# A change to a kernel

A Trainium2 kernel in raw Bass. Each change is traced through the code before it is run; then its result is given, and at the end why.

## The inputs

The reference program's inputs, by name, type and shape:

~~~text
x: float32 [100000, 48]
src: int32 [25000]
dst: int32 [25000]
edge_attr_40: float32 [25000, 40]
edge_weight: float32 [25000]
node_type_119: int32 [100000]
node_vec: float32 [100000]
L0_gnn_W1: float32 [48, 40]
L0_gnn_b1: float32 [48]
L0_gnn_W2: float32 [48, 48]
L0_gnn_b2: float32 [48]
L0_gnn_emb: float32 [119, 32]
L0_gnn_adaptW: float32 [32, 32]
L0_gnn_gamma: float32 [48]
L0_gnn_beta: float32 [48]
~~~

## The kernel

This version passes the check below.

~~~python
from contextlib import ExitStack
import concourse.bass as bass
from concourse import mybir
ALU = mybir.AluOpType
ACT = mybir.ActivationFunctionType
BF16 = mybir.dt.bfloat16
F32 = mybir.dt.float32
I32 = mybir.dt.int32
AX_X = mybir.AxisListType.X
P = 128
N = 100000
H = 48
E = 25000
R_ATTR = 40
NZ = 119
G = 32
CUTOFF = 6.0
EPS = 1e-5
TOT_MIN = 1e-8
C = 4
EC = C * P
A = 2
B = C // A
NCH = -(-E // EC)
EPAD = NCH * EC
NT = NCH * C
RING = 4
PEEL = RING + 1
assert (NCH - PEEL) % RING == 0
W = H + 2
S = H + 1
TRASH = N
LOADS = 11
PAD_ROW = N + 2 * P
SUM_J = 784
SUM_ROWS = P * SUM_J
CLEAR_J = 28
CLEAR_REP = 1
assert SUM_ROWS > PAD_ROW and SUM_J % (CLEAR_J * CLEAR_REP) == 0
ZK = 4
ZR = ZK * P
ZW = -(-N // ZR)
NJ = N // P
REST = N - NJ * P
XJ = NJ + 1
CJ = 17
CA = 10
TRING = 4
NST = XJ // CJ
TPEEL = 6
assert (NST - TPEEL) % TRING == 0
ARENA = 14096
BK = 65
assert NST * CJ == XJ
XLOOP = (NCH - PEEL) * CJ
SET_PHASE = 10
SET_VTS = 39
SET_TOTAL = 45
TRAIL = 7
OA, OB, OC = 2, 10, 14
UA, UB = 14, 15
SPLIT = ((0, CA), (CA, CJ))
LAST = 6
def gnn_resnorm(nc, x, table, src_row, cols, src_col, weight, attr, z_rows, z_before, w1, b1, w2, emb_t, adapt_t,
                gamma, beta, out):
    sums = nc.dram_tensor("sums", (SUM_ROWS, S), F32, kind="Internal").ap()
    ctx = ExitStack()
    with ctx:
        def sb(name, shape, dt):
            return ctx.enter_context(nc.sbuf_tensor(name, shape, dt))
        def sem(name):
            return ctx.enter_context(nc.semaphore(name))
        def bank(name):
            return ctx.enter_context(nc.psum_tensor(name, [P, 512], F32))
        xc = sb("xc", [P, XJ, H], F32)
        arena = sb("arena", [P, ARENA], F32)
        at = [0]
        def carve(n, dt=F32, parts=P):
            size = n if dt != BF16 else -(-n // 2)
            at[0] += size
            assert at[0] <= ARENA
            a = arena[0:parts, at[0] - size:at[0]]
            return (a if dt == F32 else a.bitcast(dt))[:, 0:n]
        def carve3(j, k, dt=F32, parts=P):
            return carve(j * k, dt, parts).rearrange("p (j k) -> p j k", k=k)
        row = [carve(EC, I32) for _ in range(RING)]
        att = [carve(B * P, parts=A * R_ATTR) for _ in range(RING)]
        hid = carve(B * P, parts=A * H + 1)
        clear = carve(CLEAR_J * S)
        over = at[0]
        mask = [carve(2 * 3 * P) for _ in range(2)]
        end = at[0]
        at[0] = over
        wt, ph, tf = carve(NT), carve(NT), carve(NT)
        ti = carve(NT, I32)
        assert at[0] <= end
        at[0] = end
        over = at[0]
        above = [carve3(ZK, EC, BF16) for _ in range(2)]
        apart = carve(EC, BF16)
        onehot = carve(EC, BF16)
        gated = carve3(C, H)
        end = at[0]
        at[0] = over
        z_own, z_bef = carve3(ZK, ZW, I32), carve3(ZK, ZW, I32)
        assert at[0] <= end
        at[0] = end
        col = [carve(C, I32) for _ in range(RING)]
        tg = [carve3(C, W) for _ in range(RING)]
        idx = [carve(C, I32) for _ in range(RING)]
        zb = carve(C, BF16)
        msg = carve3(C, H)
        rhs = carve3(C, S)
        agg = [carve3(C, S) for _ in range(2)]
        wj_a, wb_a = carve(C), carve(C)
        cnt, moved, adapt, z2 = carve(C), carve(C), carve(C), carve(C)
        picked = carve3(C, NZ, BF16)
        found = carve3(C, ZW, BF16)
        msum = carve3(C, 1)
        xsum = carve3(2 * CJ, 1)
        srci = carve(NT, I32)
        srcf, trash, cw, zcol = carve(NT), carve(NT), carve(NT), carve(NT)
        zdiff = carve3(ZK, ZW, BF16)
        tri = carve(2 * P)
        ident = carve(P, BF16)
        lane = carve(1)
        flip = carve(ZK)
        edge = carve(ZK)
        types = carve(NZ)
        nodes = carve(ZW)
        w1s = carve(A * H, parts=A * R_ATTR)
        b1s = carve(1, parts=A * H)
        w2s = carve(A * H, parts=A * H + 1)
        embs, vts = carve(NZ, parts=G), carve(NZ, parts=G)
        adps = carve(G, parts=G)
        pair = [carve(NZ, BF16, parts=NZ) for _ in range(3)]
        prest = carve(NZ, parts=NZ)
        edge_end = at[0]
        at[0] = 0
        agg_t = [carve3(CJ, S) for _ in range(TRING)]
        y_t = [carve3(CJ, H) for _ in range(TRING)]
        z_t = [carve3(CJ, H) for _ in range(TRING)]
        sq1 = carve3(CJ, H)
        sq2 = carve3(CJ, H)
        gam = sb("gam", [P, 1, H], F32)
        bet = sb("bet", [P, 1, H], F32)
        bsum = sb("bsum", [P, 1, 1], F32)
        eps = sb("eps", [P, 1], F32)
        identf = sb("identf", [P, P], F32)
        mean_w = sb("mean_w", [P, P], F32)
        ones = sb("ones", [BK, P], BF16)
        bet_k = sb("bet_k", [BK, 1, H], BF16)
        rm = sb("rm", [P, CJ, 1], F32)
        rt = [sb(f"rt{n}", [P, CJ, 1], F32) for n in range(2)]
        ss = [sb(f"ss{n}", [P, CJ, 1], F32) for n in range(2)]
        sd = [sb(f"sd{n}", [P, CJ, 1], F32) for n in range(2)]
        rs1 = [sb(f"rs1_{n}", [P, CJ, 1], F32) for n in range(2)]
        rs2 = [sb(f"rs2_{n}", [P, CJ, 1], F32) for n in range(TRING)]
        bet_part = sb("bet_part", [P, 1, H], BF16)
        vsum = [sb(f"vsum{n}", [P, CJ, 1], F32) for n in range(2)]
        ps = [ctx.enter_context(nc.psum_tensor(f"ps{n}", [P, 2, 512], F32)) for n in range(4)]
        p_type, p_hid = ps[0][:, 0, :], ps[0][:, 1, :]
        p_gate, p_pair = ps[1][:, 0, :], ps[1][:, 1, :]
        p_agg = ps[2][:, 0, :]
        p_look = [ps[3][:, n, :] for n in range(2)]
        p_z = ps
        s_w = sem("s_w")
        s_x = sem("s_x")
        s_xp = [sem(f"s_xp{r}") for r in range(RING)]
        s_clear = sem("s_clear")
        s_zero = sem("s_zero")
        s_col = [sem(f"s_col{r}") for r in range(RING)]
        s_row = [sem(f"s_row{r}") for r in range(RING)]
        s_tg = [sem(f"s_tg{r}") for r in range(RING)]
        s_sc = sem("s_sc")
        s_pool = sem("s_pool")
        s_pe = sem("s_pe")
        s_cst = sem("s_cst")
        s_xpad = sem("s_xpad")
        s_set = sem("s_set")
        s_vt = sem("s_vt")
        s_pair0 = sem("s_pair0")
        s_sin = sem("s_sin")
        s_ab = sem("s_ab")
        s_apart = sem("s_apart")
        s_look = sem("s_look")
        s_found = sem("s_found")
        s_zb = sem("s_zb")
        s_bc = sem("s_bc")
        s_oh = sem("s_oh")
        s_aa = sem("s_aa")
        s_ad = sem("s_ad")
        s_g1 = sem("s_g1")
        s_si = sem("s_si")
        s_g2 = sem("s_g2")
        s_wj = sem("s_wj")
        s_wb = sem("s_wb")
        s_gp = sem("s_gp")
        s_mask = sem("s_mask")
        s_moved = sem("s_moved")
        s_idx = sem("s_idx")
        s_m1 = sem("s_m1")
        s_m2 = sem("s_m2")
        s_msg = sem("s_msg")
        s_ag = sem("s_ag")
        s_ev = sem("s_ev")
        s_xs = sem("s_xs")
        s_xd = sem("s_xd")
        s_agg = [sem(f"s_agg{q}") for q in range(TRING)]
        s_out = [sem(f"s_out{q}") for q in range(TRING)]
        s_rm, s_rt, s_t, s_y, s_q1, s_s1, s_d1, s_r1, s_u, s_v, s_vs, s_pv, s_z, s_q2, s_s2, s_d2, s_r2, s_o, s_op, s_ua, s_ud = (
            sem(n) for n in ("s_rm", "s_rt", "s_t", "s_y", "s_q1", "s_s1", "s_d1", "s_r1", "s_u", "s_v", "s_vs",
                             "s_pv", "s_z", "s_q2", "s_s2", "s_d2", "s_r2", "s_o", "s_op",
                             "s_ua", "s_ud"))
        block = ctx.enter_context(nc.Block())
        def chunks(eng, body, start=PEEL, end=NCH):
            for c in range(start):
                body(c, c)
            assert start >= PEEL - 1 and (end - start) % RING == 0
            with eng.Fori(0, (end - start) // RING) as i:
                for k in range(RING):
                    body(i * RING + (start + k), start + k)
        def nth(c, first, ring, each):
            if isinstance(c, int):
                return (c // ring + 1) * each
            return (c - first % ring) * (each // ring) + each
        def row_z(q, a, b):
            n = int(a >= CA)
            return p_z[q][:, n, (a - n * CA) * H:(b - n * CA) * H].rearrange("p (j k) -> p j k", k=H)
        def turns(eng, body):
            for n in range(TPEEL):
                body(n, n, lambda lag, n=n: n >= lag)
            with eng.Fori(0, (NST - TPEEL) // TRING) as i:
                for k in range(TRING):
                    body(i * TRING + (TPEEL + k), TPEEL + k, lambda lag: True)
            for n in range(NST, NST + LAST):
                body(n, n, lambda lag, n=n: n - lag < NST)
        @block.sync
        def _(sp):
            x_v = x[0:NJ * P, :].rearrange("(p j) c -> p j c", p=P)
            for r in range(TRING):
                sp.sem_inc(s_out[r], 16)
            def load(m, f, ahead=True):
                if ahead:
                    r = f % RING
                    if f >= RING:
                        sp.wait_ge(s_tg[r], nth(m, f, RING, 64) - 64)
                    sp.dma_start(col[r][:, :], cols[bass.ds(m, 1)].rearrange("a p k -> (a p) k")).then_inc(s_col[r], 16)
                if f >= 1:
                    c, r = m - 1, (f - 1) % RING
                    if f > RING:
                        sp.wait_ge(s_mask, c - (RING - 1))
                        sp.wait_ge(s_ab, c - (RING - 1))
                        sp.wait_ge(s_g1, c - (RING - 1))
                    sp.dma_start(row[r][:, :], src_row[bass.ds(c, 1), :].partition_broadcast(P).rearrange("p a k -> p (a k)")).then_inc(s_row[r], 16)
                    sp.dma_start(att[r], attr[bass.ds(c, 1)].rearrange("a r k -> (a r) k")).then_inc(s_row[r], 16)
                if ahead and f >= PEEL:
                    lo = (m - PEEL) * CJ
                    sp.dma_start(xc[:, bass.ds(lo, CJ), :], x_v[:, bass.ds(lo, CJ), :]).then_inc(s_xp[f % RING], 16)
            chunks(sp, load)
            load(NCH, NCH, ahead=False)
            sp.wait_ge(s_xpad, 1)
            sp.dma_start(xc[:, XLOOP:NJ, :], x_v[:, XLOOP:NJ, :]).then_inc(s_x, 16)
            sp.dma_start(xc[0:REST, NJ, :], x[NJ * P:N, :]).then_inc(s_x, 16)
            sums_v = sums[0:NJ * P, :].rearrange("(p j) c -> p j c", p=P)
            out_v = out[0:NJ * P, :].rearrange("(p j) c -> p j c", p=P)
            sp.wait_ge(s_sc, NCH * 64)
            sp.wait_ge(s_gp, NCH)
            sp.wait_ge(s_ag, NCH)
            def fetch(k, f):
                q = f % TRING
                if f >= TRING:
                    sp.wait_ge(s_t, k - (TRING - 1))
                for a, b in ((0, CJ // 2), (CJ // 2, CJ)):
                    sp.dma_start(agg_t[q][:, a:b, :], sums_v[:, bass.ds(k * CJ + a, b - a), :]).then_inc(s_agg[q], 16)
            def store(k, f):
                sp.wait_ge(s_o, k + 1)
                sp.wait_ge(s_op, k + 1)
                sp.dma_start(out_v[:, bass.ds(k * CJ, CJ), :], z_t[f % TRING]).then_inc(s_out[f % TRING], 16)
            first = TRAIL + 2
            for k in range(first):
                fetch(k, k)
                if k >= TRAIL:
                    store(k - TRAIL, k - TRAIL)
            last = NST - 1
            assert (last - first) % TRING == 0
            with sp.Fori(0, (last - first) // TRING) as i:
                for k in range(TRING):
                    fetch(i * TRING + (first + k), first + k)
                    store(i * TRING + (first + k - TRAIL), first + k - TRAIL)
            q = last % TRING
            sp.wait_ge(s_t, last - (TRING - 1))
            sp.dma_start(agg_t[q][:, 0:CJ - 1, :], sums_v[:, last * CJ:NJ, :]).then_inc(s_agg[q], 16)
            sp.dma_start(agg_t[q][0:REST, CJ - 1, :], sums[NJ * P:N, :]).then_inc(s_agg[q], 16)
            for k in range(last - TRAIL, last):
                store(k, k)
            sp.wait_ge(s_o, NST)
            sp.wait_ge(s_op, NST)
            sp.dma_start(out_v[:, last * CJ:NJ, :], z_t[q][:, 0:CJ - 1, :]).then_inc(s_out[q], 16)
            sp.dma_start(out[NJ * P:N, :], z_t[q][0:REST, CJ - 1, :]).then_inc(s_out[q], 16)
            for r in range(TRING):
                sp.wait_ge(s_out[r], 16 * (1 + len(range(r, NST, TRING)) + (r == q)))
        @block.gpsimd
        def _(pool):
            nc.gpsimd.memset(clear, 0.0).then_inc(s_clear, 1)
            nc.gpsimd.memset(tri[:, :], 1.0).then_inc(s_cst, 1)
            nc.gpsimd.memset(ident[:, :], 0.0).then_inc(s_cst, 1)
            nc.gpsimd.iota(lane[:, :], [[0, 1]], base=0, channel_multiplier=-1,
                           allow_small_or_imprecise_dtypes=True).then_inc(s_cst, 1)
            nc.gpsimd.iota(types[:, :], [[2, NZ]], base=0, channel_multiplier=0,
                           allow_small_or_imprecise_dtypes=True).then_inc(s_cst, 1)
            nc.gpsimd.iota(trash[:, :].rearrange("p (g b) -> p g b", b=2), [[0, NT // 2], [P, 2]], base=TRASH,
                           channel_multiplier=1, allow_small_or_imprecise_dtypes=True).then_inc(s_cst, 1)
            nc.gpsimd.iota(nodes[:, :], [[1, ZW]], base=0, channel_multiplier=0,
                           allow_small_or_imprecise_dtypes=True).then_inc(s_cst, 1)
            nc.gpsimd.iota(edge[:, :], [[-P * ZW, ZK]], base=0, channel_multiplier=-ZW,
                           allow_small_or_imprecise_dtypes=True).then_inc(s_cst, 1)
            nc.gpsimd.memset(flip[:, :], -1.0).then_inc(s_cst, 1)
            nc.gpsimd.memset(identf[:, :], 0.0).then_inc(s_cst, 1)
            nc.gpsimd.memset(mean_w[:, :], 0.0).then_inc(s_cst, 1)
            nc.gpsimd.memset(ones[:, :], 1.0).then_inc(s_cst, 1)
            pool.wait_ge(s_cst, 11)
            nc.gpsimd.affine_select(out=identf[:, :], in_=identf[:, :], compare_op=ALU.not_equal, fill=1.0,
                                    base=0, pattern=[[-1, P]], channel_multiplier=1).then_inc(s_cst, 1)
            nc.gpsimd.affine_select(out=mean_w[:, :], in_=mean_w[:, :], compare_op=ALU.not_equal, fill=-1.0 / H,
                                    base=0, pattern=[[-1, P]], channel_multiplier=1).then_inc(s_cst, 1)
            nc.gpsimd.affine_select(out=flip[:, :], in_=flip[:, :], compare_op=ALU.not_equal, fill=1.0,
                                    base=0, pattern=[[P, ZK]], channel_multiplier=1).then_inc(s_cst, 1)
            nc.gpsimd.affine_select(out=tri[:, P:2 * P], in_=tri[:, P:2 * P], compare_op=ALU.is_ge, fill=0.0,
                                    base=0, pattern=[[-1, P]], channel_multiplier=1).then_inc(s_cst, 1)
            nc.gpsimd.affine_select(out=ident[:, :], in_=ident[:, :], compare_op=ALU.not_equal, fill=1.0,
                                    base=0, pattern=[[-1, P]], channel_multiplier=1).then_inc(s_cst, 1)
            def gather(c, f, ts):
                r = f % RING
                if 0 in ts:
                    pool.wait_ge(s_col[r], nth(c, f, RING, 16))
                    if f >= RING:
                        pool.wait_ge(s_msg, c - (RING - 1))
                pool.sem_inc(s_pool, 1)
                for t in ts:
                    pool.indirect_dma_start(tg[r][:, t, :], None, table, bass.IndirectOffsetOnAxis(
                        ap=col[r][:, t:t + 1], axis=0)).then_inc(s_tg[r], 16)
            def scatter(c, f, g):
                r, q = f % RING, f % 2
                if g == 0:
                    pool.wait_ge(s_ev, c + 1)
                    pool.wait_ge(s_idx, c + 1)
                if not (f == 0 and g == 0):
                    pool.wait_ge(s_sc, c * 64 + 32 * g)
                else:
                    pool.wait_ge(s_zero, 16 * (SUM_J // (CLEAR_J * CLEAR_REP)))
                pool.sem_inc(s_pool, 1)
                for t in (2 * g, 2 * g + 1):
                    pool.indirect_dma_start(sums, bass.IndirectOffsetOnAxis(ap=idx[r][:, t:t + 1], axis=0),
                                            agg[q][:, t, :], None, compute_op=ALU.add).then_inc(s_sc, 16)
            LAG = 4
            def turn(c, f):
                gather(c, f, (0, 1))
                if f >= LAG:
                    scatter(c - LAG, f - LAG, 0)
                gather(c, f, (2, 3))
                if f >= LAG:
                    scatter(c - LAG, f - LAG, 1)
            chunks(pool, turn)
            for c in range(NCH - LAG, NCH):
                scatter(c, c, 0)
                scatter(c, c, 1)
            def turn_t(n, f, on):
                if on(3):
                    k, q, h = n - 3, (f - 3) % TRING, (f - 3) % 2
                    pool.wait_ge(s_r1, k + 1)
                    nc.gpsimd.tensor_tensor(y_t[q][:, 0:UA, :], y_t[q][:, 0:UA, :], rs1[h][:, 0:UA, :].broadcast_to([P, UA, H]),
                                            ALU.mult).then_inc(s_u, 1)
                if on(1):
                    k, q, h = n - 1, (f - 1) % TRING, (f - 1) % 2
                    pool.wait_ge(s_rt, k + 1)
                    if f >= TRING + 1:
                        pool.wait_ge(s_vs, k - (TRING - 1))
                        pool.wait_ge(s_pv, k - (TRING - 1))
                    nc.gpsimd.tensor_tensor(y_t[q], agg_t[q][:, :, 0:H], rt[h][:, :, :].broadcast_to([P, CJ, H]),
                                            ALU.mult).then_inc(s_t, 1)
                if on(3):
                    k, q = n - 3, (f - 3) % TRING
                    pool.wait_ge(s_u, k + 1)
                    pool.wait_ge(s_ua, k + 1)
                    pool.wait_ge(s_ud, k + 1)
                    nc.gpsimd.tensor_tensor(y_t[q], y_t[q], gam[:, :, :].broadcast_to([P, CJ, H]), ALU.mult).then_inc(s_v, 1)
            turns(pool, turn_t)
        @block.scalar
        def _(act):
            big = CLEAR_J * CLEAR_REP
            zeros = clear.rearrange("p (a k) -> p a k", a=1).broadcast_to([P, CLEAR_REP, CLEAR_J * S])
            def zero(n):
                act.dma_start(sums.rearrange("(p j) c -> p (j c)", p=P)[:, n * big * S:(n + 1) * big * S].rearrange(
                    "p (a k) -> p a k", a=CLEAR_REP), zeros).then_inc(s_zero, 16)
            act.dma_start(srci[:, :], src_col).then_inc(s_w, 16)
            act.dma_start(wt[:, :], weight).then_inc(s_w, 16)
            act.wait_ge(s_clear, 1)
            for n in range(2):
                zero(n)
            act.dma_start(embs[:, :], emb_t).then_inc(s_w, 16)
            act.dma_start(adps[:, :], adapt_t).then_inc(s_w, 16)
            act.dma_start(z_own, z_rows).then_inc(s_w, 16)
            act.dma_start(z_bef, z_before).then_inc(s_w, 16)
            act.dma_start(w1s[:, :], w1).then_inc(s_w, 16)
            act.dma_start(b1s[:, :], b1).then_inc(s_w, 16)
            act.dma_start(w2s[:, :], w2).then_inc(s_w, 16)
            act.dma_start(gam[:, 0, :], gamma.partition_broadcast(P).rearrange("p a k -> p (a k)")).then_inc(s_w, 16)
            act.dma_start(bet[:, 0, :], beta.partition_broadcast(P).rearrange("p a k -> p (a k)")).then_inc(s_w, 16)
            for n in range(2, SUM_J // big):
                zero(n)
            act.wait_ge(s_set, SET_PHASE)
            nc.scalar.activation(tf[:, :], ph[:, :], ACT.Sin, scale=6.283185).then_inc(s_sin, 1)
            act.wait_ge(s_w, 16 * LOADS)
            act.wait_ge(s_set, SET_TOTAL)
            def compare(c, f, ks):
                if 0 in ks:
                    act.wait_ge(s_row[f % RING], nth(c, f, RING, 32))
                    if f >= 2:
                        act.wait_ge(s_look, 2 * (c - 1))
                for k in ks:
                    last = nc.scalar.activation(above[f % 2][:, k, :], row[f % RING], ACT.Sign, bias=edge[:, k:k + 1])
                if ZK - 1 in ks:
                    last.then_inc(s_ab, 1)
            def one_hot(c, f):
                act.wait_ge(s_bc, c + 1)
                nc.scalar.activation(apart, p_type[:, 0:EC], ACT.Abs, bias=lane).then_inc(s_apart, 1)
                act.wait_ge(s_apart, c + 1)
                if f >= 1:
                    act.wait_ge(s_aa, c)
                nc.scalar.activation(onehot, apart, ACT.Relu, scale=-1.0, bias=1.0).then_inc(s_oh, 1)
            def layer(c, f):
                act.wait_ge(s_g1, c + 1)
                if f >= 1:
                    act.wait_ge(s_g2, c)
                nc.scalar.activation(hid[0:A * H, :], p_hid[0:A * H, 0:B * P], ACT.Silu, bias=b1s).then_inc(s_si, 1)
            def gates(c, f):
                act.wait_ge(s_g2, c + 1)
                act.wait_ge(s_wb, c + 1)
                if f >= 1:
                    act.wait_ge(s_m1, c)
                for t in range(C):
                    last = nc.scalar.activation(gated[:, t, :], p_gate[:, t * H:(t + 1) * H], ACT.Identity,
                                                scale=wj_a[:, t:t + 1], bias=wb_a[:, t:t + 1])
                last.then_inc(s_gp, 1)
            def evacuate(c, f):
                act.wait_ge(s_ag, c + 1)
                if f >= 2:
                    act.wait_ge(s_sc, (c - 1) * 64)
                nc.scalar.activation(agg[f % 2], p_agg[:, 0:C * S].rearrange("p (t k) -> p t k", k=S),
                                     ACT.Copy).then_inc(s_ev, 1)
            def turn(c, f, more=True):
                if more:
                    compare(c + 1, f + 1, (0, 1))
                    one_hot(c + 1, f + 1)
                    layer(c + 1, f + 1)
                    compare(c + 1, f + 1, (2,))
                gates(c, f)
                if f >= 1:
                    evacuate(c - 1, f - 1)
                if more:
                    compare(c + 1, f + 1, (3,))
            compare(0, 0, range(ZK))
            one_hot(0, 0)
            layer(0, 0)
            chunks(act, turn, PEEL - 1, NCH - 1)
            turn(NCH - 1, NCH - 1, more=False)
            evacuate(NCH - 1, NCH - 1)
            def scaled(k, f, a, b):
                q = f % TRING
                for j in range(a, b):
                    last = nc.scalar.activation(z_t[q][:, j, :], row_z(q, j, j + 1)[:, 0, :], ACT.Copy, scale=rs2[q][:, j, :])
                return last
            def turn_t(n, f, on):
                if on(5):
                    k, q = n - 5, (f - 5) % TRING
                    act.wait_ge(s_z, k + 1)
                    if f >= 6:
                        act.wait_ge(s_s2, k)
                    for a, b in SPLIT:
                        last = nc.scalar.activation(sq2[:, a:b, :], row_z(q, a, b), ACT.Square)
                    last.then_inc(s_q2, 1)
                if on(6):
                    act.wait_ge(s_r2, n - 5)
                    scaled(n - 6, f - 6, 0, OA)
                if on(2):
                    k = n - 2
                    act.wait_ge(s_s1, k + 1)
                    if f >= 3:
                        act.wait_ge(s_r1, k)
                    nc.scalar.activation(sd[0][:, :, :], ss[0][:, :, :], ACT.Sqrt, scale=1.0 / H, bias=eps[:, :]).then_inc(s_d1, 1)
                if on(6):
                    scaled(n - 6, f - 6, OA, OB)
                if on(5):
                    k = n - 5
                    act.wait_ge(s_s2, k + 1)
                    if f >= 6:
                        act.wait_ge(s_r2, k)
                    nc.scalar.activation(sd[1][:, :, :], ss[1][:, :, :], ACT.Sqrt, scale=1.0 / H, bias=eps[:, :]).then_inc(s_d2, 1)
                if on(6):
                    act.wait_ge(s_op, n - 5)
                    scaled(n - 6, f - 6, OB, OC).then_inc(s_o, 1)
                if on(2):
                    k, q, h = n - 2, (f - 2) % TRING, (f - 2) % 2
                    act.wait_ge(s_r1, k + 1)
                    for j in range(UA, UB):
                        last = nc.scalar.activation(y_t[q][:, j, :], y_t[q][:, j, :], ACT.Copy, scale=rs1[h][:, j, :])
                    last.then_inc(s_ua, 1)
                if on(1):
                    k, q = n - 1, (f - 1) % TRING
                    act.wait_ge(s_y, k + 1)
                    if f >= 2:
                        act.wait_ge(s_s1, k)
                    nc.scalar.activation(sq1, y_t[q], ACT.Square).then_inc(s_q1, 1)
            turns(act, turn_t)
        @block.vector
        def _(dve):
            done = [0]
            def link(ins):
                done[0] += 1
                ins.then_inc(s_set, 1)
                dve.wait_ge(s_set, done[0])
            V = nc.vector
            V.memset(xc[:, NJ, :], 0.0).then_inc(s_xpad, 1)
            link(V.memset(eps[:, :], EPS))
            link(V.memset(hid, 1.0))
            dve.wait_ge(s_w, 16 * LOADS)
            link(V.tensor_scalar(ph[:, :], wt[:, :], 1.0 / (2 * CUTOFF), None, ALU.mult))
            link(V.tensor_copy(ti[:, :], ph[:, :]))
            link(V.tensor_copy(tf[:, :], ti[:, :]))
            link(V.scalar_tensor_tensor(ph[:, :], ph[:, :], 0.25, tf[:, :], ALU.add, ALU.subtract))
            link(V.tensor_scalar(tf[:, :], ph[:, :], 0.5, None, ALU.is_gt))
            link(V.tensor_tensor(ph[:, :], ph[:, :], tf[:, :], ALU.subtract))
            link(V.tensor_scalar(tf[:, :], ph[:, :], -0.5, None, ALU.is_lt))
            link(V.tensor_tensor(ph[:, :], ph[:, :], tf[:, :], ALU.add))
            assert done[0] == SET_PHASE
            link(V.tensor_copy(srcf[:, :], srci[:, :]))
            dve.wait_ge(s_cst, 16)
            dve.wait_ge(s_sin, 1)
            link(V.tensor_scalar(zcol[:, :], srcf[:, :], 1.0 / ZW, None, ALU.mult))
            link(V.tensor_copy(ti[:, :], zcol[:, :]))
            link(V.tensor_copy(ph[:, :], ti[:, :]))
            link(V.scalar_tensor_tensor(zcol[:, :], ph[:, :], -float(ZW), srcf[:, :], ALU.mult, ALU.add))
            link(V.tensor_scalar(ph[:, :], zcol[:, :], 0.0, float(ZW), ALU.is_lt, ALU.mult))
            link(V.tensor_tensor(zcol[:, :], zcol[:, :], ph[:, :], ALU.add))
            link(V.tensor_scalar(ph[:, :], zcol[:, :], float(ZW), float(ZW), ALU.is_ge, ALU.mult))
            link(V.tensor_tensor(zcol[:, :], zcol[:, :], ph[:, :], ALU.subtract))
            link(V.tensor_scalar(edge[:, :], edge[:, :], 0.5, None, ALU.add))
            for k in range(ZK):
                link(V.scalar_tensor_tensor(zdiff[:, k, :], z_bef[:, k, :], flip[:, k:k + 1], z_own[:, k, :], ALU.mult, ALU.add))
            link(V.tensor_tensor(trash[:, :], trash[:, :], srcf[:, :], ALU.subtract))
            link(V.reduce_sum(bsum[:, :, :], bet[:, :, :], axis=AX_X))
            link(V.scalar_tensor_tensor(bet[:, :, :], bsum[:, :, :].broadcast_to([P, 1, H]), -1.0 / H, bet[:, :, :], ALU.mult, ALU.add))
            link(V.memset(bet_k[:, :, :], 0.0))
            for n in range(3):
                link(V.tensor_copy(bet_part[:, :, :], bet[:, :, :]))
                link(V.tensor_copy(bet_k[32 * n:32 * n + 1, :, :], bet_part[32 * n:32 * n + 1, :, :]))
                if n < 2:
                    link(V.tensor_tensor(bet[:, :, :], bet[:, :, :], bet_part[:, :, :], ALU.subtract))
            link(V.tensor_scalar(tf[:, :], tf[:, :], 0.5, 0.5, ALU.mult, ALU.add))
            link(V.scalar_tensor_tensor(cw[:, :], wt[:, :], CUTOFF, tf[:, :], ALU.is_lt, ALU.mult))
            dve.wait_ge(s_vt, 1)
            link(V.tensor_copy(vts[:, :], p_hid[0:G, 0:NZ]))
            s_vts = done[0]
            dve.wait_ge(s_pair0, 1)
            link(V.tensor_copy(prest[:, :], p_pair[0:NZ, 0:NZ]))
            for n in range(3):
                link(V.tensor_copy(pair[n][:, :], prest[:, :]))
                if n < 2:
                    link(V.tensor_tensor(prest[:, :], prest[:, :], pair[n][:, :], ALU.subtract))
            assert done[0] == SET_TOTAL and s_vts == SET_VTS
            def partner(c, f):
                dve.wait_ge(s_tg[f % RING], nth(c, f, RING, 64))
                if f >= 1:
                    dve.wait_ge(s_bc, c)
                V.tensor_copy(zb, tg[f % RING][:, :, H + 1].bitcast(I32)).then_inc(s_zb, 1)
            def select(c, f, g):
                dve.wait_ge(s_look, c * 2 + (g + 1))
                for b in range(2):
                    t = 2 * g + b
                    last = V.scalar_tensor_tensor(found[:, t, :], nodes[:, :], zcol[:, bass.ds(c * C + t, 1)],
                                                  p_look[g][:, b * ZW:(b + 1) * ZW], ALU.is_equal, ALU.mult,
                                                  accum_out=z2[:, t:t + 1])
                last.then_inc(s_found, 1)
            def compare(c, f, g):
                q, r = f % 2, f % RING
                if g == 0:
                    dve.wait_ge(s_row[r], nth(c, f, RING, 32))
                    if f >= 2:
                        dve.wait_ge(s_ag, c - 1)
                    if f >= 1:
                        dve.wait_ge(s_moved, c)
                for b in range(2):
                    t = 2 * g + b
                    last = V.scalar_tensor_tensor(
                        mask[q][:, g * 3 * P + b * P:g * 3 * P + b * P + (b + 1) * P],
                        row[r][:, 2 * g * P:(2 * g + b + 1) * P], srcf[:, bass.ds(c * C + t, 1)],
                        tri[:, (1 - b) * P:2 * P], ALU.is_equal, ALU.mult, accum_out=cnt[:, t:t + 1])
                if g == 1:
                    last.then_inc(s_mask, 1)
            def chunk(c, f, more=True):
                r = f % RING
                if more:
                    partner(c + 1, f + 1)
                select(c, f, 0)
                compare(c, f, 0)
                select(c, f, 1)
                dve.wait_ge(s_aa, c + 1)
                dve.wait_ge(s_found, c * 2 + 2)
                for t in range(C):
                    last = V.scalar_tensor_tensor(picked[:, t, :], types[:, :], z2[:, t:t + 1],
                                                  p_pair[:, t * NZ:(t + 1) * NZ], ALU.is_equal, ALU.mult,
                                                  accum_out=adapt[:, t:t + 1])
                last.then_inc(s_ad, 1)
                if f >= 1:
                    dve.wait_ge(s_gp, c)
                V.tensor_tensor(wj_a[:, :], cw[:, bass.ds(c * C, C)], tg[r][:, :, H], ALU.mult).then_inc(s_wj, 1)
                dve.wait_ge(s_wj, c + 1)
                dve.wait_ge(s_ad, c + 1)
                V.tensor_tensor(wb_a[:, :], wj_a[:, :], adapt[:, :], ALU.mult).then_inc(s_wb, 1)
                piece = f >= PEEL - 1 and more
                if piece:
                    lo = (c - (PEEL - 1)) * CJ
                    dve.wait_ge(s_xp[(f + 1) % RING], (c - f) * (16 // RING) + 16)
                    V.reduce_sum(xsum[:, 0:CJ, :], xc[:, bass.ds(lo, CJ), :], axis=AX_X).then_inc(s_xs, 1)
                compare(c, f, 1)
                dve.wait_ge(s_mask, c + 1)
                V.scalar_tensor_tensor(moved[:, :], cnt[:, :], 1.5, trash[:, bass.ds(c * C, C)],
                                       ALU.is_gt, ALU.mult).then_inc(s_moved, 1)
                dve.wait_ge(s_gp, c + 1)
                V.tensor_tensor(msg[:, :, :], gated[:, :, :], tg[r][:, :, 0:H], ALU.mult).then_inc(s_m1, 1)
                dve.wait_ge(s_moved, c + 1)
                if f >= RING:
                    dve.wait_ge(s_sc, (c - (RING - 1)) * 64)
                V.tensor_tensor(idx[r][:, :], moved[:, :], srcf[:, bass.ds(c * C, C)], ALU.add).then_inc(s_idx, 1)
                if f >= 1:
                    dve.wait_ge(s_ag, c)
                V.tensor_copy(rhs[:, :, H], tg[r][:, :, H])
                dve.wait_ge(s_m1, c + 1)
                V.reduce_sum(msum[:, :, :], msg[:, :, :], axis=AX_X).then_inc(s_m2, 1)
                if piece:
                    dve.wait_ge(s_xs, c - (PEEL - 2))
                    V.scalar_tensor_tensor(xc[:, bass.ds(lo, CJ), :], xsum[:, 0:CJ, :].broadcast_to([P, CJ, H]), -1.0 / H,
                                           xc[:, bass.ds(lo, CJ), :], ALU.mult, ALU.add).then_inc(s_xd, 1)
                dve.wait_ge(s_m2, c + 1)
                V.scalar_tensor_tensor(rhs[:, :, 0:H], msum[:, :, :].broadcast_to([P, C, H]), -1.0 / H,
                                       msg[:, :, :], ALU.mult, ALU.add).then_inc(s_msg, 1)
            partner(0, 0)
            chunks(dve, chunk, PEEL - 1, NCH - 1)
            chunk(NCH - 1, NCH - 1, more=False)
            dve.wait_ge(s_x, 32)
            lo = XLOOP
            V.reduce_sum(xsum[:, :, :], xc[:, lo:XJ, :], axis=AX_X).then_inc(s_xs, 1)
            dve.wait_ge(s_xs, NCH - PEEL + 1)
            V.scalar_tensor_tensor(xc[:, lo:XJ, :], xsum[:, :, :].broadcast_to([P, XJ - lo, H]), -1.0 / H,
                                   xc[:, lo:XJ, :], ALU.mult, ALU.add).then_inc(s_xd, 1)
            def turn_t(n, f, on):
                if on(2):
                    k = n - 2
                    dve.wait_ge(s_q1, k + 1)
                    if f >= 3:
                        dve.wait_ge(s_d1, k)
                    V.reduce_sum(ss[0][:, :, :], sq1, axis=AX_X).then_inc(s_s1, 1)
                if on(4):
                    k, q, h = n - 4, (f - 4) % TRING, (f - 4) % 2
                    dve.wait_ge(s_v, k + 1)
                    if f >= 6:
                        dve.wait_ge(s_z, k - 1)
                    V.reduce_sum(vsum[h][:, :, :], y_t[q], axis=AX_X).then_inc(s_vs, 1)
                if on(2):
                    k, h = n - 2, (f - 2) % 2
                    dve.wait_ge(s_d1, k + 1)
                    if f >= 4:
                        dve.wait_ge(s_u, k - 1)
                        dve.wait_ge(s_ua, k - 1)
                    V.reciprocal(rs1[h][:, :, :], sd[0][:, :, :]).then_inc(s_r1, 1)
                if on(5):
                    k = n - 5
                    dve.wait_ge(s_q2, k + 1)
                    if f >= 6:
                        dve.wait_ge(s_d2, k)
                    V.reduce_sum(ss[1][:, :, :], sq2, axis=AX_X).then_inc(s_s2, 1)
                if on(2):
                    k, q, h = n - 2, (f - 2) % TRING, (f - 2) % 2
                    dve.wait_ge(s_r1, k + 1)
                    V.tensor_tensor(y_t[q][:, UB:CJ, :], y_t[q][:, UB:CJ, :], rs1[h][:, UB:CJ, :].broadcast_to([P, CJ - UB, H]),
                                    ALU.mult).then_inc(s_ud, 1)
                if on(1):
                    k, q = n - 1, (f - 1) % TRING
                    dve.wait_ge(s_t, k + 1)
                    V.tensor_tensor(y_t[q], y_t[q], xc[:, bass.ds(k * CJ, CJ), :], ALU.add).then_inc(s_y, 1)
                if on(0):
                    r = f % TRING
                    dve.wait_ge(s_agg[r], nth(n, f, TRING, 32))
                    if f >= 1:
                        dve.wait_ge(s_rt, n)
                    V.tensor_scalar(rm[:, :, :], agg_t[r][:, :, H:S], TOT_MIN, None, ALU.max).then_inc(s_rm, 1)
                if on(5):
                    k, q = n - 5, (f - 5) % TRING
                    dve.wait_ge(s_d2, k + 1)
                    dve.wait_ge(s_out[q], nth(k, f - 5, TRING, 16))
                    V.reciprocal(rs2[q][:, :, :], sd[1][:, :, :]).then_inc(s_r2, 1)
                if on(0):
                    dve.wait_ge(s_rm, n + 1)
                    if f >= 2:
                        dve.wait_ge(s_t, n - 1)
                    V.reciprocal(rt[f % 2][:, :, :], rm[:, :, :]).then_inc(s_rt, 1)
                if on(5):
                    k, q = n - 5, (f - 5) % TRING
                    dve.wait_ge(s_r2, k + 1)
                    V.tensor_tensor(z_t[q][:, OC:CJ, :], row_z(q, OC, CJ), rs2[q][:, OC:CJ, :].broadcast_to([P, CJ - OC, H]),
                                    ALU.mult).then_inc(s_op, 1)
            turns(dve, turn_t)
        @block.tensor
        def _(pe):
            mm = nc.tensor.matmul
            pe.wait_ge(s_w, 16 * LOADS)
            mm(p_hid[0:G, 0:NZ], adps[:, :], embs[:, :], start=True, stop=True).then_inc(s_vt, 1)
            pe.wait_ge(s_set, SET_VTS)
            mm(p_pair[0:NZ, 0:NZ], vts[:, :], embs[:, :], start=True, stop=True).then_inc(s_pair0, 1)
            pe.wait_ge(s_set, SET_TOTAL)
            pe.wait_ge(s_cst, 16)
            def spread(c, f):
                pe.wait_ge(s_zb, c + 1)
                if f >= 1:
                    pe.wait_ge(s_apart, c)
                for t in range(C):
                    last = mm(p_type[:, t * P:(t + 1) * P], zb[:, t:t + 1].broadcast_to([P, P]), ident[:, :],
                              start=True, stop=True)
                last.then_inc(s_bc, 1)
            def layer1(c, f):
                pe.wait_ge(s_row[f % RING], nth(c, f, RING, 32))
                if f >= 1:
                    pe.wait_ge(s_si, c)
                pe.sem_inc(s_pe, 1)
                mm(p_hid[0:A * H, 0:B * P], w1s, att[f % RING], start=True, stop=True).then_inc(s_g1, 1)
            def pairs(c, f):
                pe.wait_ge(s_oh, c + 1)
                if f >= 1:
                    pe.wait_ge(s_ad, c)
                for t in range(C):
                    for n in range(3):
                        last = mm(p_pair[:, t * NZ:(t + 1) * NZ], onehot[0:NZ, t * P:(t + 1) * P], pair[n],
                                  start=(n == 0), stop=(n == 2))
                last.then_inc(s_aa, 1)
            def layer2(c, f):
                pe.wait_ge(s_si, c + 1)
                if f >= 1:
                    pe.wait_ge(s_gp, c)
                for b in range(B):
                    last = mm(p_gate[:, b * A * H:(b + 1) * A * H], hid[:, b * P:(b + 1) * P], w2s,
                              start=True, stop=True)
                last.then_inc(s_g2, 1)
            def lookup(c, f):
                pe.wait_ge(s_ab, c + 1)
                for g in range(2):
                    if f >= 1:
                        pe.wait_ge(s_found, 2 * c - (1 - g))
                    for b in range(2):
                        t = 2 * g + b
                        for k in range(ZK):
                            last = mm(p_look[g][:, b * ZW:(b + 1) * ZW], above[f % 2][:, k, t * P:(t + 1) * P],
                                      zdiff[:, k, :], start=(k == 0), stop=(k == ZK - 1))
                    last.then_inc(s_look, 1)
            def group(c, f):
                pe.wait_ge(s_msg, c + 1)
                if f >= 1:
                    pe.wait_ge(s_ev, c)
                mk = mask[f % 2]
                for g in range(2):
                    o = g * 3 * P
                    t = 2 * g
                    mm(p_agg[:, t * S:(t + 1) * S], mk[:, o:o + P], rhs[:, t, :], start=True, stop=False)
                    mm(p_agg[:, t * S:(t + 1) * S], mk[:, o + P:o + 2 * P], rhs[:, t + 1, :], start=False, stop=True)
                    last = mm(p_agg[:, (t + 1) * S:(t + 2) * S], mk[:, o + 2 * P:o + 3 * P], rhs[:, t + 1, :],
                              start=True, stop=True)
                last.then_inc(s_ag, 1)
            def turn(c, f, more=True):
                if more:
                    spread(c + 1, f + 1)
                    layer1(c + 1, f + 1)
                if f >= 1:
                    group(c - 1, f - 1)
                if more:
                    pairs(c + 1, f + 1)
                    layer2(c + 1, f + 1)
                    lookup(c + 1, f + 1)
            spread(0, 0)
            layer1(0, 0)
            pairs(0, 0)
            layer2(0, 0)
            lookup(0, 0)
            chunks(pe, turn, PEEL - 1, NCH - 1)
            turn(NCH - 1, NCH - 1, more=False)
            group(NCH - 1, NCH - 1)
            def turn_t(n, f, on):
                if not on(4):
                    return
                k, q, h = n - 4, (f - 4) % TRING, (f - 4) % 2
                pe.wait_ge(s_out[q], nth(k, f - 4, TRING, 16))
                pe.sem_inc(s_pe, 1)
                for a, b in SPLIT:
                    mm(row_z(q, a, b), ones[:, :], bet_k[:, :, :].broadcast_to([BK, b - a, H]), start=True, stop=False)
                    mm(row_z(q, a, b), identf[:, :], xc[:, bass.ds(k * CJ + a, b - a), :], start=False, stop=False)
                pe.wait_ge(s_v, k + 1)
                pe.sem_inc(s_pe, 1)
                for a, b in SPLIT:
                    last = mm(row_z(q, a, b), identf[:, :], y_t[q][:, a:b, :], start=False, stop=False)
                last.then_inc(s_pv, 1)
                pe.wait_ge(s_vs, k + 1)
                pe.sem_inc(s_pe, 1)
                for a, b in SPLIT:
                    last = mm(row_z(q, a, b), mean_w[:, :], vsum[h][:, a:b, :].broadcast_to([P, b - a, H]), start=False, stop=True)
                last.then_inc(s_z, 1)
            turns(pe, turn_t)
def kernel(x, src, dst, edge_attr_40, edge_weight, node_type_119, node_vec, L0_gnn_W1, L0_gnn_b1, L0_gnn_W2, L0_gnn_b2,
           L0_gnn_emb, L0_gnn_adaptW, L0_gnn_gamma, L0_gnn_beta):
    import numpy as np
    import concourse.bacc as bacc
    from concourse.bass_utils import run_bass_kernel_spmd
    def padded(a, fill):
        rows = np.full((EPAD - E,) + a.shape[1:], fill, a.dtype)
        return np.concatenate([np.asarray(a), rows])
    x = np.asarray(x)
    table = np.empty((N, W), np.float32)
    table[:, 0:H] = x
    table[:, H] = np.asarray(node_vec)
    table.view(np.int32)[:, H + 1] = np.asarray(node_type_119)
    src_p = padded(src, PAD_ROW)
    dst_p = padded(dst, 0)
    z = np.concatenate([np.asarray(node_type_119), np.zeros(ZR * ZW - N, node_type_119.dtype)]).reshape(ZR, ZW)
    z_before = np.roll(z, 1, axis=0)
    w1 = np.zeros((A * R_ATTR, A * H), np.float32)
    w2 = np.zeros((A * H + 1, A * H), np.float32)
    for a in range(A):
        w1[a * R_ATTR:(a + 1) * R_ATTR, a * H:(a + 1) * H] = np.asarray(L0_gnn_W1).T
        w2[a * H:(a + 1) * H, a * H:(a + 1) * H] = np.asarray(L0_gnn_W2).T
        w2[A * H, a * H:(a + 1) * H] = np.asarray(L0_gnn_b2)
    arrays = {
        "in_x": x,
        "in_table": table,
        "in_src_row": src_p.reshape(NCH, EC),
        "in_cols": dst_p.reshape(NCH, C, P).transpose(0, 2, 1),
        "in_src_col": src_p.reshape(NT, P).T,
        "in_weight": padded(edge_weight, 0).reshape(NT, P).T,
        "in_attr": padded(edge_attr_40, 0).reshape(NCH, B, A, P, R_ATTR).transpose(0, 2, 4, 1, 3).reshape(
            NCH, A * R_ATTR, B * P),
        "in_z_rows": z.reshape(ZK, P, ZW).transpose(1, 0, 2),
        "in_z_before": z_before.reshape(ZK, P, ZW).transpose(1, 0, 2),
        "in_w1": w1,
        "in_b1": np.tile(np.asarray(L0_gnn_b1), A).reshape(A * H, 1),
        "in_w2": w2,
        "in_emb_t": np.asarray(L0_gnn_emb).T,
        "in_adapt_t": np.asarray(L0_gnn_adaptW).T,
        "in_gamma": np.asarray(L0_gnn_gamma).reshape(1, H),
        "in_beta": np.asarray(L0_gnn_beta).reshape(1, H),
    }
    arrays = {k: np.ascontiguousarray(a) for k, a in arrays.items()}
    nc = bacc.Bacc("TRN2", target_bir_lowering=False, num_devices=1)
    args = [nc.dram_tensor(k, a.shape, mybir.dt.from_np(a.dtype), kind="ExternalInput").ap() for k, a in arrays.items()]
    out = nc.dram_tensor("out", (N, H), F32, kind="ExternalOutput").ap()
    gnn_resnorm(nc, *args, out)
    r = run_bass_kernel_spmd(nc, [arrays], core_ids=[0])
    return r.results[0]["out"]
~~~

## The check

Each version is built for the chip and then run in the instruction-level simulator with its race detector on. The run must end, and the outputs must be finite and agree with the reference within bounds. A version can fail by a data race, a semaphore race, a deadlock, NaN or inf, wrong values, a read of memory that it has not written, or a refusal by the build. The simulator fills memory that was never written with NaN and refuses most reads of bytes that still belong to an earlier tile. The race detector takes semaphore waits and drains, with what follows from them, as order. Queue order serves between TensorE's matmuls and transposes, except in the row-tile case below; on another engine it does not order a compute instruction's write after an earlier compute instruction's read, whatever the distance. It also counts as data races, when nothing orders them, two engines on one PSUM bank and 32-partition quadrant, reads included; two matmuls from different row tiles of one tiling mode into one bank and quadrant; and two Pool instructions in which different Q7 cores both read or both write the same 16 partitions, the cores being counted from each operand's start partition. A wait on an engine's compute instruction covers its earlier compute instructions. Most reads of SBUF or PSUM bytes last written under another tensor's name are refused, padding included.

## Change 1, to the kernel above

~~~diff
--- before.py
+++ after.py
@@ -57,7 +57,7 @@
 SET_VTS = 39
 SET_TOTAL = 45
 TRAIL = 7
-OA, OB, OC = 2, 10, 14
+OA, OB, OC = 2, 11, 14
 UA, UB = 14, 15
 SPLIT = ((0, CA), (CA, CJ))
 LAST = 6
@@ -490,6 +490,7 @@
                         act.wait_ge(s_r1, k)
                     nc.scalar.activation(sd[0][:, :, :], ss[0][:, :, :], ACT.Sqrt, scale=1.0 / H, bias=eps[:, :]).then_inc(s_d1, 1)
                 if on(6):
+                    act.wait_ge(s_op, n - 5)
                     scaled(n - 6, f - 6, OA, OB)
                 if on(5):
                     k = n - 5
@@ -498,20 +499,19 @@
                         act.wait_ge(s_r2, k)
                     nc.scalar.activation(sd[1][:, :, :], ss[1][:, :, :], ACT.Sqrt, scale=1.0 / H, bias=eps[:, :]).then_inc(s_d2, 1)
                 if on(6):
-                    act.wait_ge(s_op, n - 5)
                     scaled(n - 6, f - 6, OB, OC).then_inc(s_o, 1)
+                if on(1):
+                    k, q = n - 1, (f - 1) % TRING
+                    act.wait_ge(s_y, k + 1)
+                    if f >= 2:
+                        act.wait_ge(s_s1, k)
+                    nc.scalar.activation(sq1, y_t[q], ACT.Square).then_inc(s_q1, 1)
                 if on(2):
                     k, q, h = n - 2, (f - 2) % TRING, (f - 2) % 2
                     act.wait_ge(s_r1, k + 1)
                     for j in range(UA, UB):
                         last = nc.scalar.activation(y_t[q][:, j, :], y_t[q][:, j, :], ACT.Copy, scale=rs1[h][:, j, :])
                     last.then_inc(s_ua, 1)
-                if on(1):
-                    k, q = n - 1, (f - 1) % TRING
-                    act.wait_ge(s_y, k + 1)
-                    if f >= 2:
-                        act.wait_ge(s_s1, k)
-                    nc.scalar.activation(sq1, y_t[q], ACT.Square).then_inc(s_q1, 1)
             turns(act, turn_t)
         @block.vector
         def _(dve):
~~~

### Trace

1. Hunks in order.
 - `OB` goes from 10 to 11. The second `scaled` call on ACT covers rows 2..10 and the third rows 11..13. This touches `z_t[q]`, `rs2[q]` and PSUM `p_z[q]`.
 - `act.wait_ge(s_op, n - 5)` moves ahead of the second `scaled`, so it now also precedes the `sd[1]` Sqrt.
 - The wait leaves its old place before the third `scaled`.
 - The `on(1)` block (`sq1` Square, waits on `s_y` and `s_s1`, increment of `s_q1`) moves before the `on(2)` block that scales row 14 of `y_t` and increments `s_ua`.

2. Row coverage: ACT writes 0..1, 2..10 and 11..13, and DVE writes `OC:CJ` = 14..16. All 17 rows are written once. `row_z(q, 10, 11)` gives n = 1 and columns 0:48, inside bank 1. Single-row calls cannot straddle the split at `CA` = 10.

3. Does row 10 now bring ACT into bank 1 while DVE reads that bank? DVE's `row_z(q, OC, CJ)` is columns 192:336 of bank 1, on the same quadrants. The Trainium skill's PSUM page counts read against read as a collision. At ACT turn n the slot holds index n-6, and `wait_ge(s_op, n - 5)` is met only once DVE's multiply for index n-6 has completed. The wait now stands before rows 2..10, so row 10 is behind it. Rows 0..1 run without it but lie in bank 0. DVE's next multiply, index n-5, uses another `p_z` slot.

4. Does PE write these banks during the reads? PE for index k+4 waits on `s_out[q]`; that store follows `s_o` and `s_op` of k. `s_o` still hangs on the last ACT row, 13, and covers the earlier ones.

5. Can the earlier `s_op` wait form a cycle? At ACT turn n it needs the end of DVE turn n-1. Take n = 6: DVE turn 5 needs
 - `s_q1` ≥ 4 (ACT turn 4);
 - `s_v` ≥ 2 (Pool turn 4, needing `s_ua` ≥ 2 from ACT turn 3);
 - `s_d1` ≥ 4, `s_q2` ≥ 1 and `s_d2` ≥ 1 (ACT turn 5);
 - `s_t` ≥ 5 (Pool turn 5, whose multiply by `rs1` needs `s_r1` ≥ 3 from DVE turn 4).

 Nothing there comes from ACT turn 6. At n = 20 the same lags give ACT turn 19 at the latest. The last case, n = 51, waits for `s_op` ≥ 46, made in DVE turn 50. The `sd[1]` Sqrt held behind it serves only DVE turn n.

6. Can Square, now before the `s_ua` producer, wait for something that needs that `s_ua`? At turn n it needs `s_y` ≥ n and `s_s1` ≥ n-1, both from DVE turn n. Before the add, that turn waits for `s_d1` ≥ n-1 and `s_q2` ≥ n-4 (both earlier in ACT turn n) and `s_ua` ≥ n-3, whose last increment is index n-4, from ACT turn n-2. Its `s_v` ≥ n-3 needs the same `s_ua` ≥ n-3. Pool's `s_t` for index n-1 follows its multiply by `rs1` for n-3, then waits on `s_vs` and `s_pv` ≥ n-4, from turn n-1; Pool's `s_v` of its previous turn again needs `s_ua` only to n-3. `s_ua` for index n-2 is first needed by Pool's `s_v` later in turn n. No cycle.

7. Edges: n = 1 runs only the Square. At n = 2 Square takes index 1 and then row 14 takes index 0, with `s_r1` ≥ 1 from DVE turn 2 before its add. At n = 46 Square takes index 45; at n = 47 only the `on(2)` part remains. The `f >= 2` guard is unchanged.

8. Is the in-place write of row 14, index n-2, ordered after the Square that read it in turn n-1? ACT queue order does not serve for that. The chain is `s_r1` ≥ n-1, whose DVE reciprocal waited on `s_d1`, whose Sqrt waited on `s_s1`, whose reduction waited on `s_q1` ≥ n-1. Closed by the `s_r1` wait. In the same turn, Square reads slot (n-1)%4 and the scaling touches slot (n-2)%4, which are disjoint. The data of `y_t` for n-2 was waited for through `s_y` a turn earlier.

9. Did anyone rely on `s_q1` covering the row-14 write? Pool waits directly on `s_ua` ≥ k+1 before the gamma multiply. DVE and PE read after `s_v`. The overwrite of `rs1[h]` waits on `s_ua` ≥ k-1. `sq1` is overwritten only after `s_s1`.

10. `z_t` and `rs2` reuse: rows 0..1 follow `s_r2`, whose reciprocal waited on `s_out[q]`, and rows 2..13 come later. No semaphore gains a second incrementer, and no new operand form appears.

11. Nothing open remains. The riskiest new access is ACT's read of row 10 in bank 1 beside DVE's read of rows 14..16, closed by `act.wait_ge(s_op, n - 5)` in its new place. The forecast is a pass.

Verdict before the run: it passes the check (chance of passing: 96 in 100).

### Result

The version passed the check.

## Why change 1 passed

A near version failed with a data race:

~~~text
PsumBankConflict: PSUM bank conflict (core 0): Activation READ(ps2) and the earlier DVE READ(ps2) both use PSUM bank 5, partitions 0-31, and nothing orders them: the earlier instruction is DVE instruction #1614 and engine Activation is only synchronized with DVE instructions through #1613.
Prior Instruction I-2663 : DVE TensorTensor wait:S[s_r2]>=43 out=[dt.float32@arena_set+8900:[[14096, 128], [1, 144]]] in=[dt.float32@ps2_set+704:[[1024, 128], [1, 144]], dt.float32@rs2_2_set+14:[[17, 128], [1, 3], [0, 48]]] op=AluOpType.mult  update:S[s_op]++1
[cut]
~~~

From that version to this one:

~~~diff
--- before.py
+++ after.py
@@ -491,4 +491,5 @@
                     nc.scalar.activation(sd[0][:, :, :], ss[0][:, :, :], ACT.Sqrt, scale=1.0 / H, bias=eps[:, :]).then_inc(s_d1, 1)
                 if on(6):
+                    act.wait_ge(s_op, n - 5)
                     scaled(n - 6, f - 6, OA, OB)
                 if on(5):
@@ -499,5 +500,4 @@
                     nc.scalar.activation(sd[1][:, :, :], ss[1][:, :, :], ACT.Sqrt, scale=1.0 / H, bias=eps[:, :]).then_inc(s_d2, 1)
                 if on(6):
-                    act.wait_ge(s_op, n - 5)
                     scaled(n - 6, f - 6, OB, OC).then_inc(s_o, 1)
                 if on(1):
~~~

The risky edit is `OB` = 11. Row 10 joins the second `scaled` call, and `row_z` places it in the second bank of `ps[q]` (`a >= CA`, `CA` = 10), columns 0:48. DVE's `row_z(q, OC, CJ)` reads rows 14..16 of the same tile, columns 192:336 of that bank. The rule comes from the stated check and the skill's PSUM page: two engines on one bank and quadrant conflict, reads included, at different columns too. `act.wait_ge(s_op, n - 5)` before `scaled(n - 6, f - 6, OA, OB)` lets ACT read row 10 only after DVE's multiply for index n-6.

The near version differs only in leaving that wait before the third call. Its message names a DVE multiply waiting `S[s_r2]>=43`, so index 42 and slot 2. Its input offset 704 = 512 + 192 is bank 2·2+1 = 5 of `ps2`. ACT was synchronized only through #1613, likely the `rs2` reciprocal behind `s_r2`; the unordered one is #1614, which updates `s_op`. The ACT read is likely row 10, the one second-bank row ahead of the late wait; its instruction is not in the printed part. With `OB` = 10 in the passing kernel, the second call ended at row 9, in the first bank.

On a chip. No chip run of this version is shown, and a pass in the simulator leaves that open.

The trace in hindsight. The forecast was right. Step 3 decided it: row 10 lies in bank 1 of `p_z[q]`, and the moved `s_op` wait stands before its read.

Step 5 is false in "serves only DVE turn n": the reduction into `ss[1]` in DVE turn n+1 also waits for it, through `dve.wait_ge(s_d2, k)` with k = n-4.

Step 6 is false in "first needed by Pool's `s_v` later in turn n": Pool turn n handles index n-3 and waits for `s_ua` ≥ n-2. Index n-2, value n-1, is first needed in Pool turn n+1. Both slips leave the no-cycle finding standing.

The pass settles for the simulator that the earlier `s_op` wait and the Square swap neither hang nor race.

To carry over. When a split constant such as `OB` moves a row between calls of a PSUM-reading engine, recompute which bank the row falls in and check that the wait on the other engine's read of that bank comes before the call that now holds the row.
